# A change to a kernel

A Trainium2 kernel in raw Bass. Each change is traced through the code before it is run; then its result is given, and at the end why.

## The inputs

From the reference program:

~~~python
kernel_name = 'mk_seq_postln_d1_jaxref_r8_5db406'
~~~

The reference program's inputs, by name, type and shape:

~~~text
L0_attn_hidden_states: float32 [1, 2048, 128]
L0_attn_Wq: float32 [128, 256]
L0_attn_Wk: float32 [128, 256]
L0_attn_Wv: float32 [128, 1024]
L0_attn_Wo: float32 [1024, 128]
L0_ffn_P_w: float32 [64, 128]
L0_ffn_U1: float32 [12, 64]
L0_ffn_U2: float32 [12, 64]
L0_ffn_U3: float32 [12, 64]
L0_ffn_W1: float32 [12, 128, 128]
L0_ffn_W2: float32 [12, 128, 128]
L0_ffn_b2: float32 [12, 128]
~~~

## The kernel

This version passes the check below. Parts that the changes do not touch are left out, as marked.

~~~python
from contextlib import ExitStack
import numpy as np
import concourse.bass as bass
from concourse import mybir
F32 = mybir.dt.float32
F32R = mybir.dt.float32r
ALU = mybir.AluOpType
ACT = mybir.ActivationFunctionType
AX_X = mybir.AxisListType.X
AX_XY = mybir.AxisListType.XY
T, D = 2048, 128
NH, DK, DV = 16, 16, 64
P = 128
NCH = T // P
GRP = 512
CPG = GRP // P
NGRP = T // GRP
NA = DK + 1
NF = NA * (NA + 1) // 2
NX = NF - P
KFW = P + 32
ND = NF // NA - 1
DE = DV + 1
VW = DE + 1
HALVES = (slice(0, P // 2), slice(P // 2, P))
NG = 4
HPB = 7
REST0 = 2 * DE + 2
EPS_Z, EPS_LN = 1e-12, 1e-5
NE, NR, TOPK = 12, 3, 3
EU = 4
NU = NE // EU
ZW = NE + 5
SENT = 3.0e38
LAST = NCH - 1
C_FORM, C_COL = 2 * P, 2 * P + KFW
UNITS = ("q0", "q1", "k0", "k1")
def slot_head(s):
    d, p, gg, jj = s // 8, (s % 8) // 4, (s % 4) // 2, s % 2
    return 4 * (2 * d + gg) + 2 * p + jj
def shape_constants():
# ... lines 42 to 65 left out
    sentinels = np.tile(-SENT / 2.0 ** np.arange(5, dtype=np.float32), (P, NR, 1)).astype(np.float32)
    return c, sentinels
def block_kernel(nc, x, xT, wqk, wkv, wo, p_w, uT, w1T, w2T, b2, consts, sents, out):
    with ExitStack() as ctx:
        def sb(name, shape, dt=F32):
            return ctx.enter_context(nc.sbuf_tensor(name, shape, dt))
        def sem(name):
            return ctx.enter_context(nc.semaphore(name))
        s01 = ctx.enter_context(nc.psum_tensor("s01", [P, 2, 512], F32))
        abcd = ctx.enter_context(nc.psum_tensor("abcd", [P, 4, 512], F32))
        ef = ctx.enter_context(nc.psum_tensor("ef", [P, 2, 512], F32))
        bank = [s01[:, 0], s01[:, 1]] + [abcd[:, b] for b in range(4)] + [ef[:, 0], ef[:, 1]]
        A, B, C, DB = bank[2:6]
        EB, FB = bank[6:8]
# ... lines 80 to 88 left out
        cst = sb("cst", [P, C_COL + 10])
        ident, mask = cst[:, 0:P], cst[:, P:2 * P]
        form = cst[:, C_FORM:C_COL]
        main_bias, rest_bias, one_col, eps_col = (cst[:, C_COL + i:C_COL + i + 1] for i in range(4))
        parity = [cst[:, C_COL + 4 + e:C_COL + 5 + e] for e in range(2)]
        block = [cst[:, C_COL + 6 + e:C_COL + 7 + e] for e in range(2)]
        three_col = cst[:, C_COL + 8:C_COL + 9]
        power_col = cst[:, C_COL + 9:C_COL + 10]
        ve, ove = sb("ve", [P, 1]), sb("ove", [P, 1])
        pw_sb = sb("pw_sb", [64, D])
        uT_sb = sb("uT_sb", [64, NR * NE])
        route_w = sb("route_w", [D, NR * NE])
        b2_sb = sb("b2_sb", [NE, D])
        sent_sb = sb("sent_sb", [P, NR, 5])
        x1_all = sb("x1_all", [P, NCH, D])
        x1T = sb("x1T", [D, 2, P])
        z_all = sb("z_all", [P, NCH, NR, ZW])
        zm_all = sb("zm_all", [P, NCH, NR, ZW])
        top_all = sb("top_all", [P, NCH, NR, 8])
        ex = sb("ex", [P, NR, NE])
        chosen = sb("chosen", [P, NR, NE])
        wsum = sb("wsum", [P, NR])
        wr = sb("wr", [P, NR])
        mix_all = sb("mix_all", [P, NCH, NR, NE])
        qk = [sb(f"qk{b}", [P, 6, GRP]) for b in range(2)]
        part_hi, part_lo = (sb(f"qk_{n}", [P, 6, P], F32R) for n in ("hi", "lo"))
# ... lines 115 to 128 left out
        yn = sb("yn", [P, NH, DV])
        yT = sb("yT", [P, NH * DV // P, P])
        stats = sb("stats", [P, 6])
        mv = sb("mv", [P, 2])
        table_probe, table_out = sb("table_probe", [P, 1]), sb("table_out", [P, 2 * NCH + 2])
        rs = sb("rs", [P, 1])
        w1_hi, w1_lo, w2_hi, w2_lo = (sb(n, [D, NE * D], F32R) for n in ("w1_hi", "w1_lo", "w2_hi", "w2_lo"))
        x1_hi, x1_lo = (sb(f"x1T_{n}", [D, P], F32R) for n in ("hi", "lo"))
        prod1, prod2 = (sb(n, [P, NE // 2 + 1, D, 2]) for n in ("prod1", "prod2"))
        steady = prod1[:].rearrange("p a d b -> p (a d b)")[:, 0:GRP]
        hsum, hh = sb("hsum", [P, D]), sb("hh", [P, D])
        hT_hi, hT_lo = sb("hT_hi", [P, P], F32R), sb("hT_lo", [P, P], F32R)
        cT = sb("cT", [NE, P])
        ostats = sb("ostats", [P, 6])
        omv, ors, oshift = sb("omv", [P, 2]), sb("ors", [P, 1]), sb("oshift", [P, 1])
        in_mask = sem("loaded_masks")
        in_qk, in_xT, in_kv, in_cst, in_routers, in_x, in_wo, in_w1, in_w2, in_b2 = (
            sem(f"loaded_{n}") for n in ("wqk_and_first_x", "xT", "wkv", "consts", "routers", "x", "wo", "w1", "w2", "b2"))
        init_v, init_g = sem("init_vector"), sem("init_gpsimd")
        unit_done, qk_ready, qk_ready_v = sem("unit_done"), sem("qk_ready"), sem("qk_ready_vector")
        qf_done, qx_done, s_done, k_done, v_done = (sem(n) for n in ("qf_done", "qx_done", "s_done", "k_done", "v_done"))
        y_done, st_done, dl_done, yt_done, wo_done = (sem(n) for n in ("y_done", "st_done", "dl_done", "yt_done", "wo_done"))
        x1t_done, z_done, rw_done = sem("x1t_done"), sem("z_done"), sem("rw_done")
        qf_ready, qx_ready, sq_ready, v_ready = sem("qf_ready"), sem("qx_ready"), sem("sq_ready"), sem("v_ready")
        st_ready, yt_ready, rs_ready, x1t_ready = sem("st_ready"), sem("yt_ready"), sem("rs_ready"), sem("x1t_ready")
        at_ready, k2_ready, kd_ready, kp_ready = sem("at_ready"), sem("k2_ready"), sem("kd_ready"), sem("kp_ready")
        yn_ready, var_ready, x1_ready = sem("yn_ready"), sem("var_ready"), sem("x1_ready")
        dl_ready, z_ready, x_parts_ready, rw_ready = sem("dl_ready"), sem("z_ready"), sem("x_parts_ready"), sem("rw_ready")
        ks_ready, kc_ready = sem("ksum_ready"), sem("key_const_ready")
        zsaved, wkv_ready, dve_step = sem("z_saved"), sem("wkv_parts_ready"), sem("dve_step")
        tops_ready, shifted, exp_ready = sem("tops_ready"), sem("logits_shifted"), sem("exp_ready")
        marks_ready, picked, sum_ready, mix_ready = (sem(n) for n in ("marks_ready", "picked", "sum_ready", "mix_ready"))
        l1_done, l2_done, turned, b2_done = (sem(n) for n in ("l1_done", "l2_done", "turned", "b2_done"))
        x1_hi_ready, x1_lo_ready = sem("x1T_hi_ready"), sem("x1T_lo_ready")
        w1_hi_ready, w1_lo_ready, w2_hi_ready, w2_lo_ready = (sem(f"{n}_ready") for n in ("w1_hi", "w1_lo", "w2_hi", "w2_lo"))
        prod1_v, prod1_a, hsum_ready, h_ready = (sem(n) for n in ("prod1_vector", "prod1_scalar", "hsum_ready", "h_ready"))
        took, h_lo_ready, b2_ready = sem("took"), sem("hidden_lo_ready"), sem("b2_ready")
        prod2_v, prod2_a, y_ready = (sem(n) for n in ("prod2_vector", "prod2_scalar", "y_ready"))
        ovar_ready, ors_ready, o_ready, out_saved = (sem(n) for n in ("ovar_ready", "ors_ready", "o_ready", "out_saved"))
        pool_step, table_ready = sem("pool_step"), sem("table_ready")
        steady_ready, wkv_rest_ready = sem("steady_ready"), sem("wkv_rest_ready")
        last_y_ready, half_sum = sem("last_y_ready"), sem("half_sum_ready")
        last_mix_turned, last_mix_took, last_o_ready = sem("last_mix_turned"), sem("last_mix_took"), sem("last_o_ready")
        wqk_ready, x_unit_ready = sem("wqk_parts_ready"), sem("x_unit_parts_ready")
        form_ready, parts_ready = sem("form_ready"), sem("qk_parts_ready")
        N_INIT_G = 5
        IN_PARTS = 3
        G_PARTS = 2
        LAG = 1
        FIRST_BANKS = [(C, FB, B)] * (NCH - 2) + [(C, DB, B), (bank[0], bank[1], EB)]
        SECOND_BANKS = [(DB, EB, C)] * (NCH - 2) + [(C, DB, B), (bank[0], DB, B)]
        ORDER, ORDER2 = (2, 0, 1), (2, 1, 0)
        KEY_BANK = [bank[0]] + [A] * (NCH - 1)
        VALUE_BANKS = [(EB, bank[1])] + [(C, B)] * (NCH - 1)
        X1_BANK = [DB] * (NCH - 1) + [A]
        TURN_Y_BANKS = [(A, EB)] * (NCH - 1) + [(A, bank[0])]
        def first_count(c, u):
            return NU * c + ORDER.index(u) + 1
        def second_count(c, u):
            return NU * c + ORDER2.index(u) + 1
        def unit_chunk(U):
            return max(0, U - 6)
        with nc.Block() as block_:
            @block_.sync
            def _(sp):
# ... lines 194 to 201 left out
                sp.dma_start(sent_sb[:], sents).then_inc(in_routers, 16)
                sp.dma_start(b2_sb[:], b2).then_inc(in_b2, 16)
                sp.wait_ge(wkv_ready, 2)
                sp.wait_ge(wkv_rest_ready, 1)
# ... lines 206 to 208 left out
                for c in range(NCH):
                    if c < LAST:
                        sp.wait_ge(o_ready, c + 1)
                    else:
                        sp.wait_ge(last_o_ready, 1)
                    sp.dma_start(out[c * P:(c + 1) * P, :], x1_all[:, c]).then_inc(out_saved, 16)
                sp.wait_ge(out_saved, 16 * NCH)
            @block_.tensor
            def _(pe):
                def keep_steady(dst, columns, rows=steady):
                    nc.tensor.matmul(dst[:, 0:columns], rows[:, 0:P], rows[:, 0:columns], start=True, stop=True)
                def project_unit(U, dst):
                    G, u = U // 4, U % 4
                    if G >= G_PARTS:
                        if U == 4 * G_PARTS:
                            pe.wait_ge(wqk_ready, 2)
                        if u == 0:
                            pe.wait_ge(x_unit_ready, 2 * (G - G_PARTS + 1))
                        in_parts(dst[:], wqk_hi[:, u], wqk_lo[:, u], xu_hi, xu_lo, slice(0, GRP)).then_inc(unit_done, 1)
                        return
                    nc.tensor.matmul(dst[:], wqk_sb[:, u], xT_all[:, G * GRP:(G + 1) * GRP],
                                     start=True, stop=True).then_inc(unit_done, 1)
                def project_first(u, dst):
                    if u == 0:
                        pe.wait_ge(in_qk, 32)
                    nc.tensor.matmul(dst[:, 0:P], wqk_sb[:, u], xT_all[:, 0:P], start=True, stop=True).then_inc(unit_done, 1)
                def project_rest(u, dst):
                    if u == 0:
                        pe.wait_ge(in_xT, 16)
                    nc.tensor.matmul(dst[:, P:GRP], wqk_sb[:, u], xT_all[:, P:GRP], start=True, stop=True).then_inc(unit_done, 1)
                def wait_qk(n):
                    G = n // CPG
                    pe.wait_ge(qk_ready_v, 3 if n else 2)
                    pe.wait_ge(qk_ready, 5 + 4 * G if n else 2)
                def query_features(n):
# ... lines 244 to 258 left out
                    if n >= 2:
                        pe.wait_ge(z_ready, n - 1)
                    if n >= 2:
                        pe.wait_ge(dl_ready, n - 1)
                    b, cols = (n // CPG) % 2, slice((n % CPG) * P, (n % CPG + 1) * P)
                    for i, part in enumerate((part_hi, part_lo) if n >= IN_PARTS else (None,)):
                        for g in range(4):
# ... lines 266 to 269 left out
                            else:
                                mm = nc.tensor.matmul(abcd[:, g, :], form[rows, 0:P], qk[b][rows, 0:4, cols],
                                                      start=True, stop=True, skip_group_check=True)
                    mm.then_inc(qf_done, 1)
                def query_rest(n):
                    pe.wait_ge(qf_ready, 2 * n)
                    b, cols = (n // CPG) % 2, slice((n % CPG) * P, (n % CPG + 1) * P)
                    for j in range(4):
                        for g in range(4):
                            rows = slice(32 * g, 32 * g + 32)
                            mm = nc.tensor.matmul(abcd[32 * j:32 * j + 32, g, 0:P], form[rows, P:KFW], qk[b][rows, j, cols],
                                                  start=True, stop=True, skip_group_check=True)
                    mm.then_inc(qx_done, 1)
                def scores(n):
                    if n:
# ... lines 285 to 289 left out
                    for t in range(2):
                        for i, (kp, qp) in enumerate(products):
                            for g in range(4):
# ... lines 293 to 296 left out
                                else:
                                    mm = nc.tensor.matmul(dst, qk[b][rows, 4 + t, cols], qk[b][rows, 2 * t:2 * t + 2, cols],
                                                          start=True, stop=True, skip_group_check=True)
                    mm.then_inc(s_done, 1)
                def in_parts(dst, xp_hi, xp_lo, w_hi, w_lo, cols):
                    nc.tensor.matmul(dst, xp_hi[:, 0:P], w_hi[:, cols], start=True, stop=False)
                    nc.tensor.matmul(dst, xp_hi[:, 0:P], w_lo[:, cols], start=False, stop=False)
                    return nc.tensor.matmul(dst, xp_lo[:, 0:P], w_hi[:, cols], start=False, stop=True)
                def keys(n):
                    if n:
                        pe.wait_ge(at_ready, 2 * n + 1)
                    pe.wait_ge(x_parts_ready, 2 * n + 2)
                    in_parts(KEY_BANK[n][:, 0:NH * DK], x_hi, x_lo, wkv_hi, wkv_lo, slice(NH * DV, NH * DV + NH * DK)).then_inc(k_done, 1)
                def values(n, u):
                    if u == 0:
                        if n:
                            pe.wait_ge(at_ready, 2 * n + 2)
                        else:
                            pe.wait_ge(wkv_ready, 2)
                        pe.wait_ge(x_parts_ready, 2 * n + 2)
                    in_parts(VALUE_BANKS[n][u][:], x_hi, x_lo, wkv_hi, wkv_lo, slice(u * 512, (u + 1) * 512)).then_inc(v_done, 1)
                def attend(k, d):
                    if d == 0:
# ... lines 320 to 324 left out
                        if k > LAG:
                            pe.wait_ge(prod2_v, 2 * (k - LAG) - 1)
                            pe.wait_ge(b2_ready, k - LAG)
                    else:
                        pe.wait_ge(yn_ready, 2 * k + 1)
# ... lines 330 to 346 left out
                    if k:
# ... lines 348 to 350 left out
                        for g in (2 * d, 2 * d + 1):
                            for p in range(2):
                                c = (g % 2) * 2 * DE
                                mm = nc.tensor.matmul(ef[:, p, c:c + 2 * DE], qx[HALVES[p], g, :],
                                                      sx[HALVES[p], g].rearrange("p a b -> p (a b)"),
                                                      start=False, stop=True, skip_group_check=True)
                    mm.then_inc(y_done, 1)
                def grow_state(k, b, heads=range(HPB)):
                    if b == 0:
# ... lines 360 to 367 left out
                    if heads[-1] == HPB - 1:
                        mm.then_inc(st_done, 1)
                def grow_delta(k):
                    if k < LAST:
# ... lines 372 to 376 left out
                    for g in range(4):
                        for j in range(4):
                            h, c = 4 * g + j, REST0 + g * DE
                            mm = nc.tensor.matmul(DB[32 * j:32 * j + 32, c:c + VW], kf[:, h, P:KFW], v1[:, h, :],
                                                  start=False, stop=True, skip_group_check=True)
                    mm.then_inc(dl_done, 1)
                def turn_y(k, u):
                    pe.wait_ge(yn_ready, 2 * k + u + 1)
                    if u == 0:
                        pe.wait_ge(qf_ready, 2 * min(k + 1, LAST) - 1)
                    if k == 0:
                        pe.wait_ge(in_mask, 16)
                    y2 = yn[:].rearrange("p h e -> p (h e)")
                    for j in range(4):
                        mm = nc.tensor.transpose(TURN_Y_BANKS[k][u][:, j * P:(j + 1) * P], y2[:, (4 * u + j) * P:(4 * u + j + 1) * P], ident)
                    mm.then_inc(yt_done, 1)
                def project_y(k):
                    if k == 0:
                        pe.wait_ge(in_wo, 16)
                    for j in range(NH * DV // P):
                        if j % 4 == 0:
                            pe.wait_ge(yt_ready, 2 * k + j // 4 + 1)
                        mm = nc.tensor.matmul(EB[:, 0:D], yT[:, j, :], wo_sb[:, j, :],
                                              start=(j == 0), stop=(j == NH * DV // P - 1))
                    mm.then_inc(wo_done, 1)
                def turn_x1(k):
                    pe.wait_ge(x1_ready, k + 1)
                    if k < LAST:
                        pe.wait_ge(dl_ready, k + 1)
                    nc.tensor.transpose(X1_BANK[k][:, 0:P], x1_all[:, k], ident).then_inc(x1t_done, 1)
                def route(k):
                    pe.wait_ge(x1t_ready, k + 1)
                    pe.wait_ge(kd_ready, min(k + 2, LAST))
                    nc.tensor.matmul(A[:, P:P + NR * NE], x1T[:, k % 2], route_w[:], start=True, stop=True).then_inc(z_done, 1)
                def first(c, u):
                    pe.wait_ge(x1_hi_ready, c + 1)
                    pe.wait_ge(x1_lo_ready, c + 1)
                    if c == 0:
                        pe.wait_ge(w1_lo_ready, NU)
                    in_parts(FIRST_BANKS[c][u][:], x1_hi, x1_lo, w1_hi, w1_lo, slice(u * EU * D, (u + 1) * EU * D)).then_inc(l1_done, 1)
                def turn(c):
                    pe.wait_ge(h_ready, c + 1)
                    pe.wait_ge(mix_ready, c + 1)
                    nc.tensor.transpose(FB[:, 2 * P:3 * P], hh[:], ident)
                    nc.tensor.transpose(FB[0:NE, 3 * P:4 * P], mix_all[:, c, 2, :], ident).then_inc(turned, 1)
                def turn_last_mix():
                    pe.wait_ge(mix_ready, LAST + 1)
                    pe.wait_ge(b2_ready, LAST)
                    nc.tensor.transpose(FB[0:NE, 3 * P:4 * P], mix_all[:, LAST, 2, :], ident).then_inc(last_mix_turned, 1)
                def turn_last_hidden():
                    pe.wait_ge(h_ready, LAST + 1)
                    pe.wait_ge(b2_ready, LAST + 1)
                    nc.tensor.transpose(FB[:, 2 * P:3 * P], hh[:], ident).then_inc(turned, 1)
                def bias2(c):
                    if c == 0:
                        pe.wait_ge(in_b2, 16)
                    if c < LAST:
                        pe.wait_ge(took, c + 1)
                        pe.wait_ge(h_lo_ready, c + 1)
                    else:
                        pe.wait_ge(last_mix_took, 1)
                    nc.tensor.matmul(FB[:, 0:D], cT[:], b2_sb[:], start=True, stop=True).then_inc(b2_done, 1)
                def second(c, u):
                    pe.wait_ge(h_lo_ready, c + 1)
                    if c == 0:
                        pe.wait_ge(w2_lo_ready, NU)
                    in_parts(SECOND_BANKS[c][u][:], hT_hi, hT_lo, w2_hi, w2_lo, slice(u * EU * D, (u + 1) * EU * D)).then_inc(l2_done, 1)
                def chunk(k):
                    n, c = k + 1, k - LAG
                    if k:
                        route(c)
                    attend(k, 0)
                    if k == 0:
                        for u in range(4):
# ... lines 451 to 465 left out
                    if k == 0:
                        pe.wait_ge(in_routers, 16 * 3)
                        nc.tensor.matmul(FB[:, 0:NR * NE], pw_sb[:], uT_sb[:], start=True, stop=True).then_inc(rw_done, 1)
                    grow_state(k, 0, range(4 if k else 0, HPB))
                    pe.wait_ge(yt_ready, 2 * k + 1)
# ... lines 471 to 525 left out
                first(f, 0)
                pe.wait_ge(z_ready, g)
                turn_y(g, 0)
                attend(g, 1)
# ... lines 530 to 532 left out
                pe.wait_ge(prod1_v, 2 * f + 2)
                turn(f)
                keep_steady(A, 512, xT_all)
                turn_x1(g)
                bias2(f)
                route(g)
                pe.wait_ge(prod1_a, f + 1)
                second(f, 2)
                second(f, 1)
                first(g, 2)
                pe.wait_ge(yt_ready, 2 * g + 2)
                first(g, 0)
                first(g, 1)
                second(f, 0)
                turn_last_mix()
                keep_steady(A, 512, xT_all)
                bias2(g)
                keep_steady(A, 512, xT_all)
                turn_last_hidden()
                keep_steady(A, 512, xT_all)
                pe.wait_ge(prod2_a, f + 1)
                second(g, 2)
                pe.wait_ge(prod2_v, 2 * f + 2)
                second(g, 1)
                pe.wait_ge(prod1_v, 2 * g + 2)
                second(g, 0)
            @block_.scalar
            def _(act):
                def take_unit(U, src):
                    G, u = U // 4, U % 4
                    act.wait_ge(unit_done, U + 5)
                    if G >= 2 and u == 0:
                        act.wait_ge(s_done, CPG * (G - 1))
                    if u >= 2:
                        nc.scalar.activation(qk[G % 2][:, 2 + u, :], src[:], ACT.Copy).then_inc(qk_ready, 1)
                    else:
                        for e in range(2):
                            last = nc.scalar.activation(qk[G % 2][:, 2 * u + e, :], src[:], ACT.Copy, scale=parity[e])
                        last.then_inc(qk_ready, 1)
                def take_first(u):
                    act.wait_ge(unit_done, u + 1)
                    nc.scalar.activation(qk[0][:, 2 + u, 0:P], abcd[:, u, 0:P], ACT.Copy).then_inc(qk_ready, 1)
                def take_rest(u):
                    act.wait_ge(unit_done, 4 + u + 1)
                    if u >= 2:
                        nc.scalar.activation(qk[0][:, 2 + u, P:GRP], abcd[:, u, P:GRP], ACT.Copy).then_inc(qk_ready, 1)
                    else:
                        for e in range(2):
                            last = nc.scalar.activation(qk[0][:, 2 * u + e, P:GRP], abcd[:, u, P:GRP], ACT.Copy, scale=parity[e])
                        last.then_inc(qk_ready, 1)
                def query_squares(n):
                    act.wait_ge(qf_done, n)
                    for p in range(2):
                        nc.scalar.activation(qf[n % 2][:, 8 * p:8 * p + 8, :],
                                             abcd[:, 2 * p:2 * p + 2, :].rearrange("p g (j n) -> p (g j) n", j=4),
                                             ACT.Square, bias=main_bias).then_inc(qf_ready, 1)
                def rest_squares(n):
                    act.wait_ge(qx_done, n)
                    nc.scalar.activation(qx[:], abcd[:, :, 0:P], ACT.Square, bias=rest_bias).then_inc(qx_ready, 1)
                def score_squares(n, p):
                    act.wait_ge(s_done, n + 1)
                    pair = abcd[:, 2 * p:2 * p + 2, :]
                    nc.scalar.activation(pair, pair, ACT.Square, bias=one_col, scale=0.25).then_inc(sq_ready, 1)
                def take_values(n, u):
                    act.wait_ge(v_done, 2 * n + u + 1)
                    nc.scalar.activation(v1[:, 8 * u:8 * u + 8, 0:DV], VALUE_BANKS[n][u][:].rearrange("p (h e) -> p h e", e=DV),
                                         ACT.Copy).then_inc(v_ready, 1)
                def take_state(k, b):
                    act.wait_ge(st_done, 2 * k + b + 1)
                    nc.scalar.activation(st[:, HPB * b:HPB * (b + 1), 0:DE],
                                         s01[:, b, 0:HPB * DE].rearrange("p (h e) -> p h e", e=DE), ACT.Copy).then_inc(st_ready, 1)
                def take_turned_y(k, u):
                    act.wait_ge(yt_done, 2 * k + u + 1)
                    nc.scalar.activation(yT[:, 4 * u:4 * u + 4, :], TURN_Y_BANKS[k][u][:].rearrange("p (j n) -> p j n", j=4),
                                         ACT.Copy).then_inc(yt_ready, 1)
                def take_turned_x1(k):
                    act.wait_ge(x1t_done, k + 1)
                    nc.scalar.activation(x1T[:, k % 2], X1_BANK[k][:, 0:P], ACT.Copy).then_inc(x1t_ready, 1)
                    if k:
                        act.wait_ge(l1_done, NU * k)
                    act.wait_ge(x1t_ready, k + 1)
                    nc.scalar.activation(x1_hi[:], x1T[:, k % 2], ACT.Copy).then_inc(x1_hi_ready, 1)
                def routing_exp(c):
                    act.wait_ge(shifted, c + 1)
                    nc.scalar.activation(ex[:], ex[:], ACT.Exp).then_inc(exp_ready, 1)
                loads = [0]
                def load_table(function):
                    nc.scalar.activation(table_out[:, loads[0]:loads[0] + 1], table_probe[:], function)
                    loads[0] += 1
                def first_products(c):
                    act.wait_ge(mix_ready, c + 1)
                    act.wait_ge(l1_done, first_count(c, 2))
                    if c:
                        act.wait_ge(hsum_ready, c)
                    src = FIRST_BANKS[c][2]
                    for j in range(EU):
                        last = nc.scalar.activation(prod1[:, EU + j // 2, :, j % 2], src[:, j * D:(j + 1) * D], ACT.Copy,
                                                    scale=mix_all[:, c, 0, 2 * EU + j:2 * EU + j + 1])
                    last.then_inc(prod1_a, 1)
                def gelu(c):
                    act.wait_ge(hsum_ready, c + 1)
                    if c:
                        act.wait_ge(turned, c)
                    nc.scalar.activation(hh[:], hsum[:], ACT.Gelu).then_inc(h_ready, 1)
                def take_hidden(c):
                    act.wait_ge(turned, c + 1)
                    if c:
                        act.wait_ge(l2_done, NU * c)
                        act.wait_ge(b2_done, c)
                    last = nc.scalar.activation(hT_hi[:], FB[:, 2 * P:3 * P], ACT.Copy)
                    if c < LAST:
                        last = nc.scalar.activation(cT[:], FB[0:NE, 3 * P:4 * P], ACT.Copy)
                    last.then_inc(took, 1)
                def take_last_mix():
                    act.wait_ge(last_mix_turned, 1)
                    act.wait_ge(b2_done, LAST)
                    nc.scalar.activation(cT[:], FB[0:NE, 3 * P:4 * P], ACT.Copy).then_inc(last_mix_took, 1)
                def second_products(c, u=2):
                    act.wait_ge(l2_done, second_count(c, u))
                    if c:
                        act.wait_ge(y_ready, c if c < LAST else c - 1)
                    src, prod = SECOND_BANKS[c][u], prod2 if c < LAST else prod1
                    for j in range(EU):
                        last = nc.scalar.activation(prod[:, 2 * u + j // 2, :, j % 2], src[:, j * D:(j + 1) * D], ACT.Copy,
                                                    scale=mix_all[:, c, 1, u * EU + j:u * EU + j + 1])
                    last.then_inc(prod2_a, 1)
                def output(c):
                    act.wait_ge(ors_ready, c + 1)
                    nc.scalar.activation(x1_all[:, c], x1_all[:, c], ACT.Identity, bias=oshift[:], scale=ors[:]).then_inc(o_ready, 1)
                def take_keys(n):
                    act.wait_ge(k_done, n + 1)
                    if n:
                        act.wait_ge(kp_ready, 2 * n)
                        act.wait_ge(kd_ready, n)
                    nc.scalar.activation(k2[:].rearrange("p h (c i) -> p h c i", c=2)[:, :, :, 0:DK],
                                         KEY_BANK[n][:, 0:NH * DK].rearrange("p (h i) -> p h i", i=DK).unsqueeze(2).broadcast_to([P, NH, 2, DK]),
                                         ACT.Copy).then_inc(k2_ready, 1)
                def key_constant(n):
                    act.wait_ge(ks_ready, n + 1)
                    if n:
                        act.wait_ge(dl_done, n)
                    nc.scalar.activation(kf[:, :, DK], ksum[:], ACT.Identity, bias=three_col, scale=-1.0).then_inc(kc_ready, 1)
# ... lines 675 to 734 left out
                load_table(ACT.Gelu)
                first_products(f)
                take_turned_y(g, 0)
                take_turned_y(g, 1)
                gelu(f)
                take_hidden(f)
                take_turned_x1(g)
                load_table(ACT.Exp)
                routing_exp(g)
                load_table(ACT.Gelu)
                first_products(g)
                second_products(f)
                take_last_mix()
                gelu(g)
                take_hidden(g)
                output(f - 1)
                second_products(g)
                output(f)
            @block_.vector
            def _(dve):
                steps = [0]
                def step(ins):
                    steps[0] += 1
                    ins.then_inc(dve_step, 1)
                    dve.wait_ge(dve_step, steps[0])
                def take_query_unit(u, count, cols):
                    dve.wait_ge(unit_done, count)
                    for e in range(2):
                        last = nc.vector.tensor_scalar(qk[0][:, 2 * u + e, cols], abcd[:, u, cols], parity[e], None, ALU.mult)
                    last.then_inc(qk_ready_v, 1)
                def normalize(k, d):
                    ob = ef[:, :, 0:4 * DE].rearrange("p b (h e) -> p b h e", e=DE)
# ... lines 767 to 775 left out
                def mask_scores(n, p):
                    heads = slice(8 * p, 8 * p + 8)
                    if n == 0 and p == 0:
                        dve.wait_ge(in_mask, 16)
                    dve.wait_ge(sq_ready, 2 * n + p + 1)
                    nc.vector.scalar_tensor_tensor(out=at[:, heads, :],
                                                   in0=abcd[:, 2 * p:2 * p + 2, :].rearrange("p g (j n) -> p (g j) n", j=4), scalar=1.0,
                                                   in1=mask.unsqueeze(1).broadcast_to([P, 8, P]),
                                                   op0=ALU.add, op1=ALU.mult).then_inc(at_ready, 1)
# ... lines 785 to 797 left out
                def add_delta(k):
                    dve.wait_ge(dl_done, k + 1)
                    nc.vector.tensor_tensor(st[:, 14:16, 0:DE], DB[:, 0:2 * DE].rearrange("p (h e) -> p h e", e=DE),
                                            st[:, 14:16, 0:DE], ALU.add)
                    rest = DB[:, REST0:REST0 + NG * DE].rearrange("p (g e) -> p g e", e=DE)
                    for e in range(2):
                        last = nc.vector.scalar_tensor_tensor(out=sx[:, :, e, :], in0=rest, scalar=block[e], in1=sx[:, :, e, :],
                                                              op0=ALU.mult, op1=ALU.add)
                    last.then_inc(dl_ready, 1)
                def add_residual(k):
                    if k == 0:
                        dve.wait_ge(in_x, 16)
                    dve.wait_ge(wo_done, k + 1)
                    step(nc.vector.tensor_tensor(EB[:, 0:D], EB[:, 0:D], x_all[:, k], ALU.add))
                    step(nc.vector.bn_stats(stats[:], EB[:, 0:D]))
                    nc.vector.bn_aggr(mv[:], stats[:]).then_inc(var_ready, 1)
                def norm(k):
                    dve.wait_ge(rs_ready, k + 1)
                    nc.vector.tensor_scalar(x1_all[:, k], EB[:, 0:D], mv[:, 0:1], rs[:], ALU.subtract, ALU.mult).then_inc(x1_ready, 1)
                def take_routes(k):
                    dve.wait_ge(z_done, k + 1)
                    nc.vector.tensor_copy(z_all[:, k, :, 0:NE], A[:, P:P + NR * NE].rearrange("p (r e) -> p r e", e=NE))\
                      .then_inc(z_ready, 1)
                def find_tops(k):
                    z, top = z_all[:, k], top_all[:, k]
                    dve.wait_ge(z_ready, k + 1)
                    for r in range(NR):
                        mx = nc.vector.max(out=top[:, r, :], in_=z[:, r, 0:NE])
                    mx.then_inc(tops_ready, 1)
                def choose(k):
                    z, zm, top = z_all[:, k], zm_all[:, k], top_all[:, k]
                    dve.wait_ge(tops_ready, k + 1)
                    step(nc.vector.tensor_reduce(out=top[:, :, TOPK:8], in_=sent_sb[:].unsqueeze(3), axis=AX_X, op=ALU.max))
                    for r in range(NR):
                        mr = nc.vector.match_replace(out=zm[:, r, :], in_to_replace=top[:, r, :], in_values=z[:, r, :], imm_value=SENT)
                    mr.then_inc(marks_ready, 1)
                def routing_sum(c):
                    dve.wait_ge(picked, c + 1)
                    step(nc.vector.reduce_sum(wsum[:], ex[:], AX_X))
                    nc.vector.reciprocal(wr[:], wsum[:]).then_inc(sum_ready, 1)
                def scale_unit(prod, u, src, weights):
                    return nc.vector.tensor_tensor(prod[:, 2 * u:2 * u + 2].rearrange("p a d b -> p a b d"),
                                                   src[:].rearrange("p (a b d) -> p a b d", a=2, b=2),
                                                   weights.rearrange("p (a b) -> p a b", b=2).unsqueeze(3).broadcast_to([P, 2, 2, D]),
                                                   ALU.mult)
                def first_mult(c, u):
                    dve.wait_ge(mix_ready, c + 1)
                    dve.wait_ge(l1_done, first_count(c, u))
                    scale_unit(prod1, u, FIRST_BANKS[c][u], mix_all[:, c, 0, EU * u:EU * (u + 1)])\
                      .then_inc(prod1_v, 1)
                def first_sum(c):
                    dve.wait_ge(prod1_v, 2 * c + 2)
                    dve.wait_ge(prod1_a, c + 1)
                    if c:
                        dve.wait_ge(h_ready, c)
                    nc.vector.reduce_sum(hsum[:], prod1[:, 0:NE // 2].rearrange("p a d b -> p d a b"), AX_XY).then_inc(hsum_ready, 1)
                def hidden_low(c):
                    dve.wait_ge(took, c + 1)
                    if c:
                        dve.wait_ge(l2_done, NU * c)
                    nc.vector.tensor_tensor(hT_lo[:], FB[:, 2 * P:3 * P], hT_hi[:], ALU.subtract).then_inc(h_lo_ready, 1)
                def add_bias2(c):
                    dve.wait_ge(b2_done, c + 1)
                    if c and c < LAST:
                        dve.wait_ge(y_ready, c)
                    prod = prod2 if c < LAST else prod1
                    nc.vector.tensor_tensor(prod[:, NE // 2, :, 0], FB[:, 0:D], x1_all[:, c], ALU.add).then_inc(b2_ready, 1)
                def second_mult(c, u):
                    dve.wait_ge(l2_done, second_count(c, u))
                    scale_unit(prod2 if c < LAST else prod1, u, SECOND_BANKS[c][u], mix_all[:, c, 1, EU * u:EU * (u + 1)])\
                      .then_inc(prod2_v, 1)
                def second_sum(c, half=None):
                    cols = slice(0, D) if half is None else slice(half * D // 2, (half + 1) * D // 2)
                    dve.wait_ge(prod2_v, 2 * c + 2)
                    dve.wait_ge(prod2_a, c + 1)
                    dve.wait_ge(b2_ready, c + 1)
                    prod = prod2 if c < LAST else prod1
                    last = nc.vector.reduce_sum(x1_all[:, c, cols], prod[:, :, cols].rearrange("p a d b -> p d a b"), AX_XY)
                    if c == LAST:
                        last.then_inc(last_y_ready, 1)
                    elif c == LAST - 1:
                        last.then_inc(half_sum, 1)
                    elif half != 0:
                        last.then_inc(y_ready, 1)
                def output_stats(c):
                    if c < LAST:
                        dve.wait_ge(y_ready, c + 1)
                        if c == LAST - 1:
                            dve.wait_ge(half_sum, 1)
                    else:
                        dve.wait_ge(last_y_ready, 1)
                    step(nc.vector.bn_stats(ostats[:], x1_all[:, c]))
                    if c:
                        dve.wait_ge(ors_ready, c)
                    nc.vector.bn_aggr(omv[:], ostats[:]).then_inc(ovar_ready, 1)
                def last_output():
                    dve.wait_ge(ors_ready, LAST + 1)
                    nc.vector.tensor_scalar(x1_all[:, LAST], x1_all[:, LAST], omv[:, 0:1], ors[:], ALU.subtract, ALU.mult).then_inc(last_o_ready, 1)
                def chunk(k):
                    n, c = k + 1, k - LAG
# ... lines 898 to 911 left out
                    normalize(k, 1)
                    if k == 0:
                        dve.wait_ge(in_routers, 16 * 3)
                        nc.vector.tensor_copy(z_all[:, :, :, NE:ZW],
                                              sent_sb[:].unsqueeze(1).broadcast_to([P, NCH, NR, ZW - NE])).then_inc(init_v, 1)
                        dve.wait_ge(rw_done, 1)
                        nc.vector.tensor_copy(route_w[:], FB[:, 0:NR * NE]).then_inc(rw_ready, 1)
                    if k:
                        first_mult(c, 0)
                    if c >= 1:
                        output_stats(c - 1)
                    if k:
                        first_mult(c, 1)
                        first_sum(c)
                    mask_scores(n, 0)
                    mask_scores(n, 1)
                    if k:
                        hidden_low(c)
                    add_residual(k)
                    if k == 0:
                        key_diagonal(n)
                    add_delta(k)
                    norm(k)
                    if k and n < LAST:
                        key_diagonal(n)
# ... lines 937 to 954 left out
                    chunk(k)
                f, g = LAST - 1, LAST
                take_routes(f)
                find_tops(f)
                normalize(g, 0)
                choose(f)
                routing_sum(f)
                second_sum(f - 1, 0)
                normalize(g, 1)
                first_mult(f, 0)
                first_mult(f, 1)
                first_sum(f)
                add_residual(g)
                second_sum(f - 1, 1)
                norm(g)
                hidden_low(f)
                add_bias2(f)
                take_routes(g)
                find_tops(g)
                choose(g)
                second_mult(f, 1)
                routing_sum(g)
                output_stats(f - 1)
                first_mult(g, 0)
                first_mult(g, 1)
                first_sum(g)
                add_bias2(g)
                second_mult(f, 0)
                hidden_low(g)
                second_sum(f, 0)
                second_mult(g, 1)
                output_stats(f)
                second_mult(g, 0)
                second_sum(g)
                output_stats(g)
                last_output()
            @block_.gpsimd
            def _(pool):
                steps = [0]
                def step(ins):
                    steps[0] += 1
                    ins.then_inc(pool_step, 1)
                    pool.wait_ge(pool_step, steps[0])
                def take_x(n):
                    if n:
                        pool.wait_ge(v_done, 2 * n)
                    cols = slice(n * P, (n + 1) * P)
                    nc.gpsimd.tensor_copy(x_hi[:], xT_all[:, cols]).then_inc(x_parts_ready, 1)
                    pool.wait_ge(x_parts_ready, 2 * n + 1)
                    nc.gpsimd.tensor_tensor(x_lo[:], xT_all[:, cols], x_hi[:], ALU.subtract).then_inc(x_parts_ready, 1)
                def unit_weights():
                    nc.gpsimd.tensor_copy(wqk_hi[:], wqk_sb[:]).then_inc(wqk_ready, 1)
                    pool.wait_ge(wqk_ready, 1)
                    nc.gpsimd.tensor_tensor(wqk_lo[:], wqk_sb[:], wqk_hi[:], ALU.subtract).then_inc(wqk_ready, 1)
                def take_unit_x(G):
                    cols, done = slice(G * GRP, (G + 1) * GRP), 2 * (G - G_PARTS)
                    if G > G_PARTS:
                        pool.wait_ge(unit_done, 4 * G + 4)
                    nc.gpsimd.tensor_copy(xu_hi[:], xT_all[:, cols]).then_inc(x_unit_ready, 1)
                    pool.wait_ge(x_unit_ready, done + 1)
                    nc.gpsimd.tensor_tensor(xu_lo[:], xT_all[:, cols], xu_hi[:], ALU.subtract).then_inc(x_unit_ready, 1)
# ... lines 1016 to 1040 left out
                def deviation(k):
                    pool.wait_ge(var_ready, k + 1)
                    step(nc.gpsimd.tensor_tensor(ve[:], mv[:, 1:2], eps_col, ALU.add))
                    nc.gpsimd.tensor_tensor(rs[:], ve[:], power_col, ALU.pow).then_inc(rs_ready, 1)
                def output_deviation(c):
                    pool.wait_ge(ovar_ready, c + 1)
                    if c:
                        pool.wait_ge(o_ready, c)
                    step(nc.gpsimd.tensor_tensor(ove[:], omv[:, 1:2], eps_col, ALU.add))
                    last = nc.gpsimd.tensor_tensor(ors[:], ove[:], power_col, ALU.pow)
                    if c < LAST:
                        step(last)
                        last = nc.gpsimd.tensor_scalar(oshift[:], omv[:, 0:1], ors[:], -1.0, ALU.mult, ALU.mult)
                    last.then_inc(ors_ready, 1)
                def shift_logits(c):
                    pool.wait_ge(tops_ready, c + 1)
                    top = top_all[:, c, :, 0].unsqueeze(2).broadcast_to([P, NR, NE])
                    nc.gpsimd.tensor_tensor(ex[:], z_all[:, c, :, 0:NE], top, ALU.subtract).then_inc(shifted, 1)
                def routing_picks(c):
                    pool.wait_ge(marks_ready, c + 1)
                    step(nc.gpsimd.tensor_scalar(chosen[:], zm_all[:, c, :, 0:NE], SENT, None, ALU.is_equal))
                    pool.wait_ge(exp_ready, c + 1)
                    nc.gpsimd.tensor_tensor(ex[:], ex[:], chosen[:], ALU.mult).then_inc(picked, 1)
                def routing_mix(c):
                    pool.wait_ge(sum_ready, c + 1)
                    nc.gpsimd.tensor_tensor(mix_all[:, c], ex[:], wr[:].unsqueeze(2).broadcast_to([P, NR, NE]), ALU.mult).then_inc(mix_ready, 1)
                def half_second_sum(c):
                    pool.wait_ge(prod2_v, 2 * c + 2)
                    pool.wait_ge(prod2_a, c + 1)
                    pool.wait_ge(b2_ready, c + 1)
                    cols = slice(D // 2, D)
                    even, odd = prod2[:, :, cols, 0], prod2[:, :, cols, 1]
# ... lines 1073 to 1077 left out
                def x1_low(c):
                    pool.wait_ge(x1_hi_ready, c + 1)
                    nc.gpsimd.tensor_tensor(x1_lo[:], x1T[:, c % 2], x1_hi[:], ALU.subtract).then_inc(x1_lo_ready, 1)
                def first_weights(u):
                    if u == ORDER[0]:
                        pool.wait_ge(in_w1, 16)
                    cols = slice(u * EU * D, (u + 1) * EU * D)
                    nc.gpsimd.tensor_copy(w1_hi[:, cols], w_raw[:, cols]).then_inc(w1_hi_ready, 1)
                    pool.wait_ge(w1_hi_ready, ORDER.index(u) + 1)
                    nc.gpsimd.tensor_tensor(w1_lo[:, cols], w_raw[:, cols], w1_hi[:, cols], ALU.subtract).then_inc(w1_lo_ready, 1)
                def second_weights(u):
                    if u == ORDER2[0]:
                        pool.wait_ge(in_w2, 16)
                    cols = slice(u * EU * D, (u + 1) * EU * D)
                    nc.gpsimd.tensor_copy(w2_hi[:, cols], w2_raw[:, cols]).then_inc(w2_hi_ready, 1)
                    pool.wait_ge(w2_hi_ready, ORDER2.index(u) + 1)
                    nc.gpsimd.tensor_tensor(w2_lo[:, cols], w2_raw[:, cols], w2_hi[:, cols], ALU.subtract).then_inc(w2_lo_ready, 1)
# ... lines 1095 to 1147 left out
def kernel(**inputs):
    import concourse.bacc as bacc
    from concourse.bass_utils import run_bass_kernel_spmd
    a = {n.removeprefix("L0_"): np.asarray(v) for n, v in inputs.items()}
    x = np.ascontiguousarray(a["attn_hidden_states"].reshape(T, D))
    consts, sents = shape_constants()
    by_tile = [[(4 * g + 2 * t + e) * DK + i for g in range(4) for e in range(2) for i in range(DK)] for t in range(2)]
    wq, wk = a["attn_Wq"], a["attn_Wk"]
    arrays = {
        "x": x,
        "xT": np.ascontiguousarray(x.T),
        "wqk": np.ascontiguousarray(np.stack([wq[:, by_tile[0]], wq[:, by_tile[1]], wk[:, by_tile[0]], wk[:, by_tile[1]]], axis=1)),
        "wkv": np.concatenate([a["attn_Wv"], wk], axis=1),
        "wo": np.ascontiguousarray(a["attn_Wo"].reshape(NH, DV, D)[[slot_head(s) for s in range(NH)]].reshape(NH * DV, D)),
        "p_w": np.ascontiguousarray(a["ffn_P_w"]),
        "uT": np.ascontiguousarray(np.concatenate([a["ffn_U1"], a["ffn_U2"], a["ffn_U3"]], axis=0).T),
        "w1T": np.ascontiguousarray(a["ffn_W1"].transpose(2, 0, 1).reshape(D, NE * D)),
        "w2T": np.ascontiguousarray(a["ffn_W2"].transpose(2, 0, 1).reshape(D, NE * D)),
        "b2": np.ascontiguousarray(a["ffn_b2"]),
        "consts": consts,
        "sents": sents,
    }
    nc = bacc.Bacc("TRN2", target_bir_lowering=False, num_devices=1)
    handles = [nc.dram_tensor(n, list(v.shape), F32, kind="ExternalInput").ap() for n, v in arrays.items()]
    out = nc.dram_tensor("out", [T, D], F32, kind="ExternalOutput").ap()
    block_kernel(nc, *handles, out)
    r = run_bass_kernel_spmd(nc, [arrays], core_ids=[0])
    return r.results[0]["out"].reshape(1, T, D)
~~~

## The check

Each version is built for the chip and then run in the instruction-level simulator with its race detector on. The run must end, and the outputs must be finite and agree with the reference within bounds. A version can fail by a data race, a semaphore race, a deadlock, NaN or inf, wrong values, a read of memory that it has not written, or a refusal by the build. The simulator fills memory that was never written with NaN and refuses most reads of bytes that still belong to an earlier tile.

## Change 1, to the kernel above

~~~diff
--- before.py
+++ after.py
@@ -98,7 +98,7 @@
         pw_sb = sb("pw_sb", [64, D])
         uT_sb = sb("uT_sb", [64, NR * NE])
         route_w = sb("route_w", [D, NR * NE])
-        b2_sb = sb("b2_sb", [NE, D])
+        b2_sb = sb("b2_sb", [P, D])
         sent_sb = sb("sent_sb", [P, NR, 5])
         x1_all = sb("x1_all", [P, NCH, D])
         x1T = sb("x1T", [D, 2, P])
@@ -138,7 +138,7 @@
         steady = prod1[:].rearrange("p a d b -> p (a d b)")[:, 0:GRP]
         hsum, hh = sb("hsum", [P, D]), sb("hh", [P, D])
         hT_hi, hT_lo = sb("hT_hi", [P, P], F32R), sb("hT_lo", [P, P], F32R)
-        cT = sb("cT", [NE, P])
+        mixT = sb("mixT", [P, 32])
         ostats = sb("ostats", [P, 6])
         omv, ors, oshift = sb("omv", [P, 2]), sb("ors", [P, 1]), sb("oshift", [P, 1])
         in_mask = sem("loaded_masks")
@@ -168,7 +168,7 @@
         pool_step, table_ready = sem("pool_step"), sem("table_ready")
         steady_ready, wkv_rest_ready = sem("steady_ready"), sem("wkv_rest_ready")
         last_y_ready, half_sum = sem("last_y_ready"), sem("half_sum_ready")
-        last_mix_turned, last_mix_took, last_o_ready = sem("last_mix_turned"), sem("last_mix_took"), sem("last_o_ready")
+        mixt_ready, last_o_ready = sem("mix_turned_ready"), sem("last_o_ready")
         wqk_ready, x_unit_ready = sem("wqk_parts_ready"), sem("x_unit_parts_ready")
         form_ready, parts_ready = sem("form_ready"), sem("qk_parts_ready")
         N_INIT_G = 5
@@ -416,16 +416,8 @@
                     in_parts(FIRST_BANKS[c][u][:], x1_hi, x1_lo, w1_hi, w1_lo, slice(u * EU * D, (u + 1) * EU * D)).then_inc(l1_done, 1)
                 def turn(c):
                     pe.wait_ge(h_ready, c + 1)
-                    pe.wait_ge(mix_ready, c + 1)
-                    nc.tensor.transpose(FB[:, 2 * P:3 * P], hh[:], ident)
-                    nc.tensor.transpose(FB[0:NE, 3 * P:4 * P], mix_all[:, c, 2, :], ident).then_inc(turned, 1)
-                def turn_last_mix():
-                    pe.wait_ge(mix_ready, LAST + 1)
-                    pe.wait_ge(b2_ready, LAST)
-                    nc.tensor.transpose(FB[0:NE, 3 * P:4 * P], mix_all[:, LAST, 2, :], ident).then_inc(last_mix_turned, 1)
-                def turn_last_hidden():
-                    pe.wait_ge(h_ready, LAST + 1)
-                    pe.wait_ge(b2_ready, LAST + 1)
+                    if c == LAST:
+                        pe.wait_ge(b2_ready, LAST + 1)
                     nc.tensor.transpose(FB[:, 2 * P:3 * P], hh[:], ident).then_inc(turned, 1)
                 def bias2(c):
                     if c == 0:
@@ -434,8 +426,13 @@
                         pe.wait_ge(took, c + 1)
                         pe.wait_ge(h_lo_ready, c + 1)
                     else:
-                        pe.wait_ge(last_mix_took, 1)
-                    nc.tensor.matmul(FB[:, 0:D], cT[:], b2_sb[:], start=True, stop=True).then_inc(b2_done, 1)
+                        pe.wait_ge(b2_ready, LAST)
+                    pe.wait_ge(mixt_ready, c + 1)
+                    for i in range(4):
+                        rows = slice(32 * i, 32 * i + 32)
+                        mm = nc.tensor.matmul(FB[rows, 0:D], mixT[rows, :], b2_sb[rows, :], start=True, stop=True,
+                                              skip_group_check=True)
+                    mm.then_inc(b2_done, 1)
                 def second(c, u):
                     pe.wait_ge(h_lo_ready, c + 1)
                     if c == 0:
@@ -544,11 +541,10 @@
                 first(g, 0)
                 first(g, 1)
                 second(f, 0)
-                turn_last_mix()
                 keep_steady(A, 512, xT_all)
                 bias2(g)
                 keep_steady(A, 512, xT_all)
-                turn_last_hidden()
+                turn(g)
                 keep_steady(A, 512, xT_all)
                 pe.wait_ge(prod2_a, f + 1)
                 second(g, 2)
@@ -638,15 +634,7 @@
                     act.wait_ge(turned, c + 1)
                     if c:
                         act.wait_ge(l2_done, NU * c)
-                        act.wait_ge(b2_done, c)
-                    last = nc.scalar.activation(hT_hi[:], FB[:, 2 * P:3 * P], ACT.Copy)
-                    if c < LAST:
-                        last = nc.scalar.activation(cT[:], FB[0:NE, 3 * P:4 * P], ACT.Copy)
-                    last.then_inc(took, 1)
-                def take_last_mix():
-                    act.wait_ge(last_mix_turned, 1)
-                    act.wait_ge(b2_done, LAST)
-                    nc.scalar.activation(cT[:], FB[0:NE, 3 * P:4 * P], ACT.Copy).then_inc(last_mix_took, 1)
+                    nc.scalar.activation(hT_hi[:], FB[:, 2 * P:3 * P], ACT.Copy).then_inc(took, 1)
                 def second_products(c, u=2):
                     act.wait_ge(l2_done, second_count(c, u))
                     if c:
@@ -744,7 +732,6 @@
                 load_table(ACT.Gelu)
                 first_products(g)
                 second_products(f)
-                take_last_mix()
                 gelu(g)
                 take_hidden(g)
                 output(f - 1)
@@ -856,6 +843,12 @@
                     if c:
                         dve.wait_ge(l2_done, NU * c)
                     nc.vector.tensor_tensor(hT_lo[:], FB[:, 2 * P:3 * P], hT_hi[:], ALU.subtract).then_inc(h_lo_ready, 1)
+                def turn_mix(c):
+                    dve.wait_ge(mix_ready, c + 1)
+                    if c:
+                        dve.wait_ge(b2_done, c)
+                    nc.vector.transpose(mixT[:], mix_all[:, c].rearrange("p r e -> p (r e)")[:, NR * NE - 32:NR * NE])\
+                      .then_inc(mixt_ready, 1)
                 def add_bias2(c):
                     dve.wait_ge(b2_done, c + 1)
                     if c and c < LAST:
@@ -921,6 +914,7 @@
                     if c >= 1:
                         output_stats(c - 1)
                     if k:
+                        turn_mix(c)
                         first_mult(c, 1)
                         first_sum(c)
                     mask_scores(n, 0)
@@ -964,6 +958,7 @@
                 first_mult(f, 0)
                 first_mult(f, 1)
                 first_sum(f)
+                turn_mix(f)
                 add_residual(g)
                 second_sum(f - 1, 1)
                 norm(g)
@@ -976,6 +971,7 @@
                 routing_sum(g)
                 output_stats(f - 1)
                 first_mult(g, 0)
+                turn_mix(g)
                 first_mult(g, 1)
                 first_sum(g)
                 add_bias2(g)
@@ -1163,7 +1159,7 @@
         "uT": np.ascontiguousarray(np.concatenate([a["ffn_U1"], a["ffn_U2"], a["ffn_U3"]], axis=0).T),
         "w1T": np.ascontiguousarray(a["ffn_W1"].transpose(2, 0, 1).reshape(D, NE * D)),
         "w2T": np.ascontiguousarray(a["ffn_W2"].transpose(2, 0, 1).reshape(D, NE * D)),
-        "b2": np.ascontiguousarray(a["ffn_b2"]),
+        "b2": np.tile(np.pad(a["ffn_b2"], ((32 - NE, 0), (0, 0))), (4, 1)),
         "consts": consts,
         "sents": sents,
     }
~~~

### Trace

1. Hunks in order.
- `b2_sb` goes from `[NE, D]` to `[P, D]`.
- `cT` `[12, 128]` is replaced by `mixT` `[P, 32]`, fp32.
- Semaphores `last_mix_turned` and `last_mix_took` go; `mixt_ready` comes.
- `turn(c)` loses the mix transpose into `FB[0:NE, 3P:4P]` and the `mix_ready` wait; `turn_last_mix` and `turn_last_hidden` go, the latter folded into `turn` with `b2_ready >= LAST + 1`.
- `bias2` becomes four K=32 matmuls on `rows` 32i..32i+32 of `mixT`, `b2_sb` and `FB`, with a wait on `mixt_ready`.
- The PE tail calls `turn(g)`.
- `take_hidden` loses the `cT` copy and `b2_done >= c`; `take_last_mix` goes with its call.
- DVE gains `turn_mix(c)` at three call sites.
- The host pads `b2` with 20 zero rows in front and tiles it four times.

2. Shapes and space. The host array is 12+20 = 32 rows by 128 columns, tiled to `[128, 128]`, and `sp.dma_start(b2_sb[:], b2)` matches it. Per partition `b2_sb` stays 512 bytes, and `mixT` is 128 bytes where `cT` took 512. SBUF does not grow.

3. Does the window hold the right columns? `mix_all[:, c]` flattens to 36 columns; `NR*NE-32` is 4, so the window is 4..35. Route r=2 sits at 24..35, at window places 20..31. The pad puts b2 row e at place 20+e. Places 0..19 hold r=0 columns 4..11 and r=1, all written by `routing_mix`, whose output is the whole `mix_all[:, c]`; finite numbers times zero give zero. The columns agree.

4. Transpose semantics. The Trainium skill's VectorE page says this engine transposes independent 32×32 blocks and not a full 128×128. For `[128, 32]`, block i gives `mixT[32i+a, t] = mix[32i+t, 4+a]`. With `mixT[rows, :]` as stationary, K is 32 window places and M is 32 tokens, so `FB[32i+t, d]` is the sum over a of mix[32i+t, 4+a] times the padded b2. That is the former product for token 32i+t. Four i values cover all 128 partitions, so `add_bias2` reads nothing unwritten in `FB[:, 0:D]`.

5. Operand legality. Transpose input and output are SBUF fp32 at 4-byte offsets (the window starts 16 bytes into its chunk's row). The matmul's operands start at partitions 0, 32, 64, 96, as the tile positions require; output starts match. `query_rest` already issues fp32 matmuls of the same 32-row, 32-column kind at such starts. PSUM output is 128 fp32 columns, inside one bank.

6. Do four row tiles in one bank collide? Matmul i uses row tile i and column tile i, and writes quadrant i of `FB` only. The Trainium skill's PSUM page quotes AWS that different row tiles cannot access one bank at once, which would reach this code taken literally. The same page gives the reason, that each bank in each partition is a separate RAM, and its measured row-tile collision is within one bank × quadrant. Here no two of the four share a quadrant or a byte. The literal sentence leaves a remaining doubt; the bank × quadrant form does not fault the code.

7. Accumulation bits. Each matmul has `start=True`, clearing bits in its own 32-partition quadrant. Together they clear the same four quadrants of `FB` that the single matmul cleared, and no group is left open, so nothing is lost for a later accumulation in `ef`.

8. `mixT` written before read, and read before rewritten? `turn_mix(c)` waits `mix_ready >= c+1`, then for c>0 `b2_done >= c`, which says `bias2(c-1)` has finished; `mm.then_inc` is on the last of its four matmuls, and matmuls complete in program order. `bias2(c)` waits `mixt_ready >= c+1`. For c=0: `mixt_ready` 1. For c=7: the write needs `b2_done` 7, the read needs `mixt_ready` 8. For c=15: 15 and 16. Each semaphore has one incrementing engine and one step per chunk, so no other increment can meet these waits. The initial load of `b2_sb` is still covered by `pe.wait_ge(in_b2, 16)` at c=0.

9. Which protections left with `take_hidden`'s `b2_done` wait? It guarded `cT`, now gone. `hT_hi` is read by `second(c-1)` and `hidden_low(c-1)`: `l2_done >= NU*c` covers the first, and `second` itself waits `h_lo_ready`, covering the second. As for `FB`, the wait on `turned` follows PE order past `bias2(c-1)`. The DVE read in `add_bias2(c-1)` precedes `first_sum(c)` on the DVE in the printed tail, and `turn(c)` waits `h_ready`, which follows `hsum_ready`. Its place inside the loop `chunk` is left out. Its call is not altered by the diff.

10. Which protections left with `turn`'s `mix_ready` wait? The PE no longer reads `mix_all`, so the wait guards nothing there; the DVE takes it over in `turn_mix`.

11. `FB` in the tail. `bias2(f)` waits `took >= 15` and `h_lo_ready >= 15`, so both readers of `FB[:, 2P:3P]` have finished. `bias2(g)` waits `b2_ready >= 15`, so `add_bias2(f)` has read columns 0..127. `turn(g)` waits `b2_ready >= 16`, so `add_bias2(g)` has finished before the hidden transpose writes the bank. No engine reads `FB` while the PE writes it.

12. Can the tail wait in a ring? DVE `turn_mix(f)` needs `mix_ready` 15, already needed by `first_mult(f, 0)`, and `b2_done` 14 from `bias2(13)`, which belongs to an earlier chunk. It comes before `norm(g)`, so PE `turn_x1(g)` and then `bias2(f)` follow. DVE `hidden_low(f)` waits `took` 15 from ACT `take_hidden(f)`, whose `turned` 15 precedes `turn_x1(g)` on PE. Then `add_bias2(f)` waits `b2_done` 15. `turn_mix(g)` sits after `first_mult(g, 0)`, which waits `l1_done` 47; `first(g, 0)` is issued before `bias2(g)`. Its own `b2_done` 15 is already seen. `first_mult(g, 1)` waits on `first(g, 1)`, also ahead. `add_bias2(g)` then has `b2_done` 16, `turn(g)` proceeds, and ACT `gelu(g)` followed by `take_hidden(g)` runs on `turned` 15 and 16. The ring does not close.

13. Loop order. `turn_mix(c)` for c=0..13 precedes `hidden_low(c)`, on which `bias2(c)` already depends, so its new wait adds no backward edge. Its `b2_done >= c` asks for `bias2(c-1)`. The exact places of `bias2` and `add_bias2` in `chunk` are left out; nothing printed puts them behind this wait.

14. New DVE neighbours. `turn_mix` has a single SBUF input, so it is not the two-quadrant instruction the VectorE page warns of. Its result is read only on PE behind `mixt_ready`, so no same-engine read follows it. The removed ACT and PE steps have no printed user left of `cT`, `last_mix_turned` or `last_mix_took`.

15. Forecast. No certain fault was found. The riskiest new access is the four row tiles writing bank `FB`; `FB[rows, 0:D]` keeps each in its own quadrant. Next comes the reuse of `mixT`, closed by `dve.wait_ge(b2_done, c)` and `pe.wait_ge(mixt_ready, c + 1)`. A pass is expected, with a same-bank conflict as the leading alternative.

Verdict before the run: it passes the check (chance of passing: 80 in 100).

### Result

The version failed with a data race.

~~~text
PsumBankConflict: PSUM bank conflict (core 0): PE WRITE(abcd) and the earlier DVE READ(abcd) both use PSUM bank 2, partitions 0-31, and nothing orders them: the earlier instruction is DVE instruction #604 and engine PE is only synchronized with DVE instructions through #602.
Prior Instruction I-6801 : DVE TensorCopy wait:S[z_done]>=16 out=[dt.float32@z_all_set+765:[[816, 128], [17, 3], [1, 12]]] in=[dt.float32@abcd_set+128:[[2048, 128], [1, 36]]]  update:S[z_ready]++1
Current Instruction I-4503 :  PE Matmult out=[dt.float32@abcd_set:[[2048, 128], [1, 512]]] in=[dt.float32@xT_all_set:[[2048, 128], [1, 512]], dt.float32@xT_all_set:[[2048, 128], [1, 128]]] start_tensor_calc=True stop_tensor_calc=True tile_size=(128, 128) tile_position=(0, 0) 
~~~

## Trying a fix

PE is about to write all 512 columns of bank 2, which is `A`, from `xT_all`, while DVE #604 reads `A[:, P:P + NR * NE]`. The read waits `z_done` 16, so it is `take_routes(g)`; PE has observed DVE only through #602. The write is the `keep_steady` after `second(f, 0)`. `turn_last_mix()` stood before it, and its wait for `mix_ready` 16 followed the read through `z_ready`, `tops_ready`, `marks_ready` and the Pool steps. The change deleted that call; `mixt_ready` 16 comes later, in `bias2(g)`. The waits after `route(g)` give nothing as late. A repair can put `z_ready` 16 before this write. The two later tail fillers follow it on PE, and the one before `turn_x1(g)` still has `z_ready` 15 and `h_ready` 15, so one place suffices.

~~~diff
--- before.py
+++ after.py
@@ -542,4 +542,5 @@
                 first(g, 1)
                 second(f, 0)
+                pe.wait_ge(z_ready, g + 1)
                 keep_steady(A, 512, xT_all)
                 bias2(g)
~~~

`z_ready` gains one per chunk at the `take_routes` copy, so 16 means that the last read of `A` is complete. That read needs only `route(g)` and the DVE work before it, whose `b2_done` 15 comes from the earlier `bias2(f)`; no ring forms. Other banks rewritten in the tail keep their own waits. What remains is a fault behind this one, in the last `mixT` turn, the `FB` writes or the values. Chance of passing: 88 in 100.

The patched version passed the check.

The patched version passed, so the added `z_ready` wait removes the reported conflict and no second fault showed; it was not run on a chip. The patch cures the fault and keeps all of change 1. Moving the filler behind `bias2(g)`, whose `mixt_ready` 16 follows the same read, would also order the pair.

## Why change 1 failed

Two engines may not use one PSUM bank and quadrant at once. The rule comes from the message and from the Trainium skill's PSUM page, by which a TensorE write and a VectorE read that meet so raise `PSUM_COLLISION`. Before the change the wait inside `turn_last_mix()` kept them apart. A write landing early would also replace the last chunk's logits. A chip is therefore exposed, though the matmuls in between may hide it by timing (not run).

The trace in hindsight. No step visited the removed block `turn_last_mix` for the waits that went with it. Step 10 treated only `turn`'s `mix_ready` wait and said "the wait guards nothing there". It assumed that a wait protects only what its own instruction reads. Step 11 then followed `FB` alone, although the PE instruction that followed the removed call writes `A`.

Step 12 lets `turn(g)` proceed from `b2_done` 16 and leaves out its wait for `h_ready` 16, so `gelu(g)` precedes it. The ring stays open all the same. Step 6's doubt about row tiles concerned `FB`; the reported bank is `A`, and the patched version keeps those four matmuls.

To carry over. When a change deletes a step together with its semaphore waits, check the instructions that follow it on the same queue: a deleted wait may have been the only thing ordering another engine's access before a later conflicting one, also in a bank or tensor that the deleted step itself did not use.
